# A change to a kernel

A Trainium2 kernel in raw Bass. Each change is traced through the code before it is run; then its result is given, and at the end why.

## The inputs

From the reference program:

~~~python
kernel_name = 'mk_xattn_ffn_d2_seqx_r4_2155e6'
~~~

The reference program's inputs, by name, type and shape:

~~~text
x: float32 [8, 256, 256]
ctx_1024: float32 [8, 256, 256]
mask_Bx1x1xS2_ff0: float32 [8, 1, 1, 256]
L0_xattn_cq_w: float32 [256, 256]
L0_xattn_cq_b: float32 [256]
L0_xattn_ck_w: float32 [256, 256]
L0_xattn_ck_b: float32 [256]
L0_xattn_cv_w: float32 [256, 256]
L0_xattn_cv_b: float32 [256]
L0_xattn_co_w: float32 [256, 256]
L0_xattn_co_b: float32 [256]
L0_xattn_co_g: float32 [256]
L0_xattn_co_be: float32 [256]
L0_xattn_sq_w: float32 [256, 256]
L0_xattn_sq_b: float32 [256]
L0_xattn_sk_w: float32 [256, 256]
L0_xattn_sk_b: float32 [256]
L0_xattn_sv_w: float32 [256, 256]
L0_xattn_sv_b: float32 [256]
L0_xattn_so_w: float32 [256, 256]
L0_xattn_so_b: float32 [256]
L0_xattn_so_g: float32 [256]
L0_xattn_so_be: float32 [256]
L0_xattn_fi_w: float32 [256, 1024]
L0_xattn_fi_b: float32 [1024]
L0_xattn_fo_w: float32 [1024, 256]
L0_xattn_fo_b: float32 [256]
L0_xattn_fo_g: float32 [256]
L0_xattn_fo_be: float32 [256]
L0_ffn_router_w: float32 [8, 256]
L0_ffn_router_b: float32 [8]
L0_ffn_experts_inter: float32 [7, 256, 1024]
L0_ffn_experts_out: float32 [7, 1024, 256]
L1_xattn_W_q: float32 [256, 256]
L1_xattn_b_q: float32 [256]
L1_xattn_W_k: float32 [256, 256]
L1_xattn_b_k: float32 [256]
L1_xattn_W_v: float32 [256, 256]
L1_xattn_b_v: float32 [256]
L1_xattn_W_o: float32 [256, 256]
L1_xattn_b_o: float32 [256]
L1_ffn_w_router: float32 [256]
L1_ffn_W1: float32 [256, 1024]
L1_ffn_b1: float32 [1024]
L1_ffn_W2: float32 [1024, 256]
L1_ffn_b2: float32 [256]
~~~

## The kernel

This version passes the check below. Parts that the changes do not touch are left out, as marked.

~~~python
from contextlib import ExitStack
import concourse.bass as bass
import numpy as np
from concourse import mybir
F32 = mybir.dt.float32
F32R = mybir.dt.float32r
U32 = mybir.dt.uint32
ACT = mybir.ActivationFunctionType
ALU = mybir.AluOpType
AX = mybir.AxisListType
P = 128
B, S, D, H = 8, 256, 256, 16
DH = D // H
NT = B * S // P
TB = S // P
KD = D // P
HG = H // 2
F = 1024
KF = F // P
NE = 7
CAP = B * S // 8
K_SELECT = S // 2
EPS = 1e-5
QSCALE = float(1.0 / np.sqrt(DH))
MASK_ROW = 3 * DH
MAX_ROW = MASK_ROW + 2
# ... lines 27 to 36 stand in the diff
SEMS = '''x_ld0 x_ld1 w_ld0 w_ld1 w_ld2 w_ld3 wraw_ld0 wraw_ld1 w_lo_s rowsF_ld rowsC_ld small_ld rowsA_ld mw_ld mask_in mask_out mask_zero zero_out
# ... lines 38 to 40 left out
    s_ps s_max mT_ps m_row st_ps exp_done pv_ps o_ev oT_ps o_norm aT_ps aT_hi_s aT_ready op_ps res_s ln_var resb_ready
    fT_ps fT_hi_s fT_ready fc1_ps gelu hid_hi hid_ready fc2_ps fres_s f_var f_sc f_nrm f_norm x_add f_var2 f_sc2 fh_ready
# ... lines 43 to 49 stand in the diff
    def __call__(self, ins):
# ... lines 51 to 53 left out
def side_by_side(*programs):
    waiting = [(next(p), n, p) for n, p in enumerate(programs)]
    while waiting:
        step, n, p = min(waiting, key=lambda w: w[:2])
        waiting.remove((step, n, p))
        try:
            waiting.append((next(p), n, p))
        except StopIteration:
            pass
def build(nc, x, ctxT, mask, wA, colA, rowA, fi, fo, fib, rw, rb, ein, eout, wC, colC, rowC, w1, w2, b1, out):
    moe_in = nc.dram_tensor("moe_in", [NE * CAP, D], F32, kind="Internal").ap()
    moe_out = nc.dram_tensor("moe_out", [NE * CAP + 1, D], F32, kind="Internal").ap()
    mask_dram = nc.dram_tensor("mask_dram", [B + 1, 2, HG, S], F32, kind="Internal").ap()
# ... lines 67 to 73 left out
    with scope[0] as root:
        ps = root.enter_context(nc.psum_tensor("ps", [P, 8 * 512], F32))
        S_PS, T_PS, PV_PS = ps[:, 0:1024], ps[:, 1024:2048], ps[:, 2048:2560]
        G = [ps[:, 2560 + 512 * i:3072 + 512 * i] for i in range(3)]
# ... lines 78 to 80 left out
        ident = sb("ident", [P, P])
# ... lines 82 to 90 left out
        res = sb("res", [P, TB, D])
        nmax = [sb(f"nmax{i}", [P, TB, 2, HG]) for i in range(2)]
        m_hi = sb("m_hi", [H, S], F32R)
        rsum = sb("rsum", [P, TB, H])
        bn = [sb(f"bn{i}", [P, TB, 6]) for i in range(2)]
        mv = [sb(f"mv{i}", [P, TB, 2]) for i in range(2)]
        var = [sb(f"var{i}", [P, TB]) for i in range(2)]
# ... lines 98 to 150 left out
        sm = {k: sem(k) for k in SEMS}
# ... lines 152 to 176 left out
        def xb(n):
            return xres[:, TB * (n % B):TB * (n % B) + TB, :]
        def used(n):
            return n // NSET + 1
        ITEMS = range(3 * B)
# ... lines 182 to 184 left out
        def first_of(n):
            return 0 if n < NA else NA
        def end_of(n):
# ... lines 188 to 193 stand in the diff
            return T_PS if n == first_of(n) and p % 2 else S_PS
# ... lines 195 to 199 left out
        def kv_start(n):
            return T_E0 + (n - NA + 5) * E_STEP if n in (NA, NA + 1) else start_of(n)
# ... lines 202 to 208 left out
        def ffn_start(f):
            return T_F0 + F_STEP * f
        NCHUNK = 16
        T_CHUNK = [6 + 9 * i for i in range(8)] + [STEP * B + 30 + 9 * i for i in range(4)] + [T_E0 + 5 + 3 * i for i in range(4)]
        def chunk(i):
            if i < 4 or i >= 12:
                a, j = (1, i) if i < 4 else (2, i - 12)
                src = wA[4 + j] if i < 4 else wC[j]
# ... lines 217 to 220 left out
            k = 2 * (i - 8)
# ... lines 222 to 228 stand in the diff
        E_USE = [E_BUF[:e].count(E_BUF[e]) for e in range(NE)]
        def expert_start(e):
            return T_E0 + E_STEP * e
# ... lines 232 to 244 left out
        with nc.Block() as block:
            @block.sync
            def _(sp):
                def setup():
# ... lines 249 to 283 left out
                def weights():
                    for i in range(NCHUNK):
# ... lines 286 to 288 left out
                        src = chunk(i)[0]
                        dst = wraw[i % 2][:] if 4 <= i < 8 else wraw[i % 2][:].rearrange("p (a n) -> p a n", a=KD)
                        sp.dma_start(dst, src).then_inc(sm[f"wraw_ld{i % 2}"], 16)
                def context(n):
                    yield kv_start(n) - 20 if n else -99
                    done = n if n < B else n - B
                    if done:
                        sp.wait_ge(sm["ctx_ready"], done)
                    sp.dma_start(ctx_raw[:], ctxT[n % B].rearrange("(k p) s -> p k s", p=P)).then_inc(sm["ctx_ld"], 16)
                def stack(n, which):
                    j = n % NSET
                    dst = qst[j] if which == "q" else kst[j]
                    for s in range(2):
                        for c in range(3):
# ... lines 303 to 309 stand in the diff
                        sp.wait_ge(sm["kst_one"], n - NA + 1)
                    elif n:
# ... lines 312 to 314 left out
                    sp.wait_ge(sm["k_split"], n + 1)
                    stack(n, "k")
                    if n < B + NSET:
# ... lines 318 to 321 left out
                        src = mask_dram[n] if n < B else mask_dram[B]
                        for s in range(2):
# ... lines 324 to 330 stand in the diff
                    elif n >= NA:
                        sp.wait_ge(sm["kst_one"], n - NA + 1)
                    elif n:
                        sp.wait_ge(sm["init_p"], 2 * n)
# ... lines 335 to 347 stand in the diff
                        sp.wait_ge(sm["op_ps"], NA)
                    elif e < 4:
# ... lines 350 to 375 left out
                sp.wait_ge(sm["st_out"], 16 * B)
                sp.wait_ge(sm["zero_out"], 16 * (NE * CAP // P + 1))
            @block.tensor
            def _(pe):
                def source(n):
# ... lines 381 to 387 stand in the diff
                        pe.wait_ge(sm["k_split"], n + 2)
                    elif n in (1, NA + 1):
                        pe.wait_ge(sm["q_split"], n)
                    elif n:
                        pe.wait_ge(sm["k_split"], n)
                    if layer(n) == SELF:
                        pe.wait_ge(sm["h_ready"], n - B + 1)
# ... lines 395 to 401 stand in the diff
                    elif n == B:
                        pe.wait_ge(sm["w_lo_s"], 4)
# ... lines 404 to 413 stand in the diff
# ... lines 414 to 417 left out
# ... lines 418 to 424 stand in the diff
                        pe.wait_ge(sm["xT_s"], 5)
                    elif n == NA + 1:
                        pe.wait_ge(sm["xT_s"], NE - 1)
# ... lines 428 to 431 left out
                def attention(n):
                    j, t0, last_item = n % NSET, start_of(n), end_of(n)
                    for p in range(HG):
# ... lines 435 to 446 left out
                        for t in range(TB):
                            for s in range(2):
                                a, b = 64 * s, 64 * s + srows(n)
# ... lines 450 to 468 stand in the diff
                            pe.wait_ge(sm["exp_done"], HG * n + p)
                        for t in range(TB):
                            for s in range(2):
                                a, b = 64 * s, 64 * s + max_row(n) + 1
# ... lines 473 to 482 stand in the diff
                        pe.wait_ge(sm["res_s"], n)
                    for t in range(TB):
# ... lines 485 to 505 stand in the diff
# ... lines 506 to 512 left out
# ... lines 513 to 527 stand in the diff
# ... lines 528 to 533 left out
                        for m in range(4 * i, 4 * i + 4):
# ... lines 535 to 537 left out
                            if m % 2:
# ... lines 539 to 545 stand in the diff
                                    pe.wait_ge(sm["w_lo_s"], 12)
                                    pe.wait_ge(sm["o_ev"], 4 * NA)
                                if k == 0 and f:
                                    pe.wait_ge(sm["fres_s"], f)
# ... lines 550 to 561 stand in the diff
# ... lines 562 to 567 left out
                    for t in range(TB):
                        for k in range(KD):
                            last = mm3(pe, G[2][:, t * 8:(t + 1) * 8], [v[:, k, t * P:(t + 1) * P] for v in LT],
# ... lines 571 to 577 stand in the diff
# ... lines 578 to 625 left out
                def mod(i):
# ... lines 627 to 629 left out
# ... lines 630 to 636 stand in the diff
# ... lines 637 to 682 left out
            def _(act):
                def setup():
                    yield -100
                    act.dma_start(mrow, mask).then_inc(sm["mask_in"], 16)
                    yield -96
                    act.wait_ge(sm["ctx_ld"], 16)
                    act.activation(c_hi[0][:], ctx_raw[:], ACT.Copy).then_inc(sm["ctx_hi_s"], 1)
                    for i, at in ((1, -95), (0, -94), (2, -11), (3, -3)):
                        yield at
                        act.wait_ge(sm[f"w_ld{i}"], 16)
                        act.activation(w0_hi[:, i], w0_raw[i], ACT.Copy, scale=QSCALE if i == 0 else 1.0).then_inc(sm["w0_hi"], 1)
                def mask_rows():
                    yield -93
                    act.wait_ge(sm["mask_s"], 1)
                    for c in range(2):
                        act.dma_start(mask_dram[0:B, c], mhl[:, c, :].bitcast(F32).unsqueeze(1).to_broadcast([B, HG, S])).then_inc(sm["mask_out"], 16)
                    yield -20
                    act.wait_ge(sm["zeros_s"], 1)
                    act.dma_start(mask_dram[B], zeros[0:2, :].unsqueeze(1).to_broadcast([2, HG, S])).then_inc(sm["mask_zero"], 16)
                def high(n, which, at):
                    part, col, bank = (q_parts, 2 * layer(n), G[0]) if which == "q" else (k_parts, 2 * layer(n) + 1, k_bank(n))
                    yield at
                    if n == 0 and which == "k":
                        act.wait_ge(sm["cols_s"], 35)
                    if n == NA and which == "k":
                        act.wait_ge(sm["rt_idx"], len(GROUPS))
                    act.wait_ge(sm[f"{which}_ps"], n + 1)
                    if n:
                        act.wait_ge(sm[f"stk_{which}{(n - 1) % NSET}"], 96 * used(n - 1))
                    for m in range(KD):
                        last = act.activation(part[:, 0, m, :], bank[:, m * S:(m + 1) * S], ACT.Identity, bias=cols[:, col, m:m + 1])
# ... lines 714 to 741 stand in the diff
                    act.activation(oext[:, u, :], PV_PS[:, S * (u % 2):S * (u % 2 + 1)], ACT.Copy).then_inc(sm["o_ev"], 1)
                def apply(dst, src, i):
                    for t in range(TB):
                        last = act.activation(dst[:, t, :], src[:, t, :], ACT.Identity, bias=nmr[i][:, t:t + 1], scale=rstd[i][:, t:t + 1])
# ... lines 746 to 757 stand in the diff
# ... lines 758 to 764 left out
# ... lines 765 to 781 stand in the diff
# ... lines 782 to 796 left out
                def mod(i):
# ... lines 798 to 808 left out
                    if i:
                        act.wait_ge(sm["upd_ps"], i)
                    act.activation(ohT[:].rearrange("p t s -> p (t s)"), S_PS[:, 512:512 + TB * P], ACT.Copy).then_inc(sm["ohT_s"], 1)
                    for m in range(KF):
                        yield t0 + 1 + 0.4 * m
                        act.wait_ge(sm["mfc1_ps"], 2 * i + m // 4 + 1)
# ... lines 815 to 821 stand in the diff
            def _(gp):
                ch = Chain(gp, sm["pchain"])
                def setup():
# ... lines 825 to 903 left out
                def attention(n):
# ... lines 905 to 912 left out
                    if a == SECOND:
# ... lines 914 to 916 left out
                        add_row(xb(n), R_SV + R_LO).then_inc(sm["resb_ready"], 1)
                    else:
                        if n == 0:
                            gp.wait_ge(sm["rowsA_ld"], 16)
                        elif n == B:
# ... lines 922 to 928 stand in the diff
                    power(1)
                    if a == SECOND:
                        normed(hb(n), xb(n), 1).then_inc(sm["h_ready"], 1)
                        gp.wait_ge(sm["h_ready"], n + 1)
                        gp.tensor_tensor(xb(n), xb(n), hb(n), ALU.add).then_inc(sm["xh_s"], 1)
                    else:
                        ch(normed(res, res, 1))
# ... lines 936 to 961 stand in the diff
                            gp.wait_ge(sm["zero_out"], 16 * (NE * CAP // P + 1))
                        for r in range(2):
                            gp.indirect_dma_start(moe_in, bass.IndirectOffsetOnAxis(ap=slu[:, t, r:r + 1], axis=0), hres[:, t, :], None,
                                                  bounds_check=NE * CAP - 1, oob_is_err=False).then_inc(sm["scat"], 16)
# ... lines 966 to 987 left out
# ... lines 988 to 993 stand in the diff
                    yield -96
                    dve.wait_ge(sm["ctx_hi_s"], 1)
                    dve.tensor_tensor(c_lo[0][:], ctx_raw[:], c_hi[0][:].bitcast(F32), ALU.subtract).then_inc(sm["ctx_ready"], 1)
                    yield -93
                    dve.wait_ge(sm["cols_s"], 32)
                    for i in (0, 2, 4):
                        dve.tensor_scalar(cols[:, i, :], cols[:, i, :], QSCALE, None, ALU.mult).then_inc(sm["cols_s"], 1)
                def mask_rows():
                    yield -94.5
                    dve.wait_ge(sm["mask_in"], 16)
                    ch(dve.tensor_scalar(mrow, mrow, -3.0e38, None, ALU.max))
                    ch(dve.tensor_copy(mhl[:, 0, :], mrow))
                    dve.tensor_tensor(mhl[:, 1, :], mrow, mhl[:, 0, :].bitcast(F32), ALU.subtract).then_inc(sm["mask_s"], 1)
                def first_weights():
                    for count, (i, at) in enumerate(((1, -95), (0, -94), (2, -10.9), (3, -3))):
                        yield at
                        dve.wait_ge(sm["w0_hi"], count + 1)
                        dve.scalar_tensor_tensor(w0_lo[:, i], w0_raw[i], QSCALE if i == 0 else 1.0, w0_hi[:, i].bitcast(F32),
                                                 ALU.mult, ALU.subtract).then_inc(sm["w0_lo"], 1)
                def second_stacks():
                    for e, j in ((2, 1), (3, 2), (6, 0)):
                        yield expert_start(e) + 8
                        dve.wait_ge(sm["efc2_ps"], e + 1)
                        dve.memset(kst[j][:].bitcast(F32), 1.0).then_inc(sm["kst_one"], 1)
                    yield T_C0 + 9
                    dve.wait_ge(sm["st_y0"], 16 * 4)
                    dve.wait_ge(sm["st_y1"], 16 * 3)
                    ch(dve.memset(vext[0][:], 1.0))
                def stats(src, i):
                    for t in range(TB):
                        last = dve.bn_stats(bn[i][:, t, :], src[:, t, :])
                    ch(last)
                    for t in range(TB):
# ... lines 1027 to 1032 stand in the diff
                    part, col, bank = (q_parts, 2 * layer(n), G[0]) if which == "q" else (k_parts, 2 * layer(n) + 1, k_bank(n))
                    yield at
                    if n == 0 and which == "k":
                        dve.wait_ge(sm["cols_s"], 35)
                    dve.wait_ge(sm[f"{which}_hi_s"], n + 1)
                    for m in range(KD):
                        last = dve.scalar_tensor_tensor(part[:, 1, m, :], bank[:, m * S:(m + 1) * S], cols[:, col, m:m + 1],
                                                        part[:, 0, m, :].bitcast(F32), ALU.add, ALU.subtract)
                    last.then_inc(sm[f"{which}_split"], 1)
# ... lines 1042 to 1048 stand in the diff
                            dve.wait_ge(sm["x_ld2"], 16)
# ... lines 1050 to 1052 left out
                            dve.wait_ge(sm["xn_ready"], n if n < B else n - B)
# ... lines 1054 to 1065 stand in the diff
                        dve.wait_ge(sm["rowsA_ld"], 16)
# ... lines 1067 to 1078 left out
                def attention(n):
                    j, t0 = n % NSET, start_of(n)
                    for p in range(HG):
                        yield t0 + 0.5 + p
# ... lines 1083 to 1114 stand in the diff
                                                            score[:, n - NA, t:t + 1])
# ... lines 1116 to 1135 stand in the diff
                        dve.wait_ge(sm["x_add"], f)
                    else:
                        dve.wait_ge(sm["h_ready"], NA)
# ... lines 1139 to 1155 stand in the diff
                def route(g):
# ... lines 1157 to 1168 left out
                    if g == 0:
                        dve.wait_ge(sm["stk_q0"], 96 * used(NA - 1))
                        dve.wait_ge(sm["stk_k0"], 96 * used(NA - 1))
                        dve.wait_ge(sm["consts_s"], 6)
                        ch(dve.memset(rt[:, RT["valid"]:RT["valid"] + 128], 0.0))
# ... lines 1174 to 1188 stand in the diff
                    dve.scalar_tensor_tensor(rmask, wts, 0.0, tmp, ALU.is_gt, ALU.mult).then_inc(sm["rt_m"], 1)
# ... lines 1190 to 1202 stand in the diff
                    ch(dve.tensor_scalar(slf[:, a:b, :], slf[:, a:b, :], float(NE * CAP), None, ALU.add))
# ... lines 1204 to 1206 left out
                def expert(e):
# ... lines 1208 to 1211 left out
                    dve.tensor_copy(YE[e % 2], e_out(e)).then_inc(sm["y_ready"], 1)
                def keep(b):
# ... lines 1214 to 1216 left out
                    for t in range(TB * b, TB * b + TB):
# ... lines 1218 to 1228 stand in the diff
                            last = dve.scalar_tensor_tensor(xres[:, tile, :], gat[:, b % 4, t, r, :], wsel[:, tile, r:r + 1], xres[:, tile, :], ALU.mult, ALU.add)
                        last.then_inc(sm["comb_a" if r == 0 else "comb_s"], 1)
                def mod(i):
# ... lines 1232 to 1249 left out
                    dve.wait_ge(sm["mfc2_ps"], i + 1)
                    dve.tensor_tensor(proc[:], PV_PS[:, 0:D], rows[:, R_SV + R_B2, :], ALU.add).then_inc(sm["proc_s"], 1)
                    yield t0 + 6
                    dve.wait_ge(sm["upd_ps"], i + 1)
                    dve.wait_ge(sm["xh_s"], i + 1)
# ... lines 1255 to 1261 stand in the diff
    import numpy as _np
# ... lines 1263 to 1299 left out
~~~

## The check

Each version is built for the chip and then run in the instruction-level simulator with its race detector on. The run must end, and the outputs must be finite and agree with the reference within bounds. A version can fail by a data race, a semaphore race, a deadlock, NaN or inf, wrong values, a read of memory that it has not written, or a refusal by the build. The simulator fills memory that was never written with NaN and refuses most reads of bytes that still belong to an earlier tile.

## Change 1, to the kernel above

~~~diff
--- before.py
+++ after.py
@@ -27,10 +27,10 @@
 SROWS = MASK_ROW + 2
 NA = 2 * B
 NSET = 3
-STEP, F_STEP, E_STEP, M_STEP = 8, 6, 7, 5
-T_F0 = STEP * (NA + 1) + 6.5
-T_E0 = T_F0 + F_STEP * (B - 1) + 23.5
-T_C0 = T_E0 + E_STEP * NE + 21
+STEP, F_STEP, E_STEP, M_STEP = 8, 13, 7, 5
+T_F0 = STEP * (NA + 1) + 3.5
+T_E0 = T_F0 + F_STEP * (B - 1) + 62
+T_C0 = T_E0 + E_STEP * NE + 24
 T_M0 = T_C0 + STEP * (B - 1) + 18.5
 (R_CV, R_CO, R_CG, R_CBE, R_SV, R_SO, R_SG, R_SBE, R_FO, R_FG, R_FBE) = range(11)
 (R_LV, R_LO, R_B2, R_RT) = range(4)
@@ -43,7 +43,7 @@
     lT_ps lT_hi_s lT_ready log_ps lg_done rt_e rt_exp rt_m cum_ps rt_idx scat
     ew_ld0 ew_ld1 ew_ld2 ew_ld3 xe_ld0 xe_ld1 xT_ps xT_s efc1_ps erelu efc2_ps y_ready st_y0 st_y1 kst_one
     gat_ld0 gat_ld1 gat_ld2 gat_ld3 comb_a comb_s xh_s score_s spread_s srow_ps onehot sel_ps selT_s ohT_ps ohT_s sig_t
-    mfc1_ps mgelu mfc2_ps proc_s upd_ps x_out st_out dchain pchain'''.split()
+    mfc1_ps mgelu mfc2_ps proc_s upd_ps x_out st_out dchain pchain bn_s rsum_s'''.split()
 class Chain:
     def __init__(self, eng, sem):
         self.eng, self.sem, self.n = eng, sem, 0
@@ -188,6 +188,8 @@
             return NA if n < NA else 3 * B
         def start_of(n):
             return STEP * n if n < NA else T_C0 + STEP * (n - NA)
+        def lead(n):
+            return 2 if n == first_of(n) else 0
         def k_bank(n):
             return G[0] if n else G[2]
         def score_pair(n, p):
@@ -222,7 +224,7 @@
             return fo[k * P:(k + 2) * P, :].rearrange("(k p) n -> p k n", p=P), flat(fo_hi[:, k:k + 2]), flat(fo_lo[:, k:k + 2]), 1.0
         GROUPS = [(0, 4), (4, 6), (6, 7), (7, 8)]
         def group_start(g):
-            return ffn_start(GROUPS[g][1] - 1) + 15.5
+            return ffn_start(GROUPS[g][1] - 1) + 46.2
         def tiles_of(g):
             return TB * GROUPS[g][0], TB * GROUPS[g][1]
         E_BUF = [0, 3, 1, 2, 0, 3, 0]
@@ -303,7 +305,7 @@
                             sp.dma_start(dst[64 * s + DH * c:64 * s + DH * (c + 1), :, :].bitcast(F32), PARTS[which][c][:, s, :].bitcast(F32)).then_inc(sm[f"stk_{which}{j}"], 16)
                 def stack_k(n):
                     j = n % NSET
-                    yield kv_start(n) - 5 if n else -9
+                    yield kv_start(n) - 6.7 if n else -9
                     if n >= NA + NSET or NSET <= n < NA:
                         sp.wait_ge(sm["st_ps"], HG * (n - NSET + 1))
                     elif n >= NA:
@@ -324,7 +326,7 @@
                             sp.dma_start(kst[j][64 * s + MASK_ROW:64 * s + MASK_ROW + 2, :, :].bitcast(F32), src).then_inc(sm[f"mask_ld{j}"], 16)
                 def stack_q(n):
                     j, t0 = n % NSET, start_of(n)
-                    yield t0 - 6.5
+                    yield t0 - 6.8
                     sp.wait_ge(sm["q_split"], n + 1)
                     if n >= NA + NSET or NSET <= n < NA:
                         sp.wait_ge(sm["st_ps"], HG * (n - NSET + 1))
@@ -335,13 +337,13 @@
                     else:
                         sp.wait_ge(sm["init_d"], 2)
                     stack(n, "q")
-                    yield t0 + 9.3
+                    yield t0 + (8.1 if lead(n) else 8.9)
                     sp.wait_ge(sm["m_row"], n + 1)
                     for s in range(2):
                         r = 64 * s + max_row(n)
                         sp.dma_start(qst[j][r:r + 1, :, :].bitcast(F32), m_hi[HG * s:HG * (s + 1), :].bitcast(F32)).then_inc(sm[f"stk_m{j}"], 16)
                 def expert_weights(e):
-                    yield (T_F0 + 2, T_F0 + 10, ffn_start(6) + 6, ffn_start(7) + 6, *(expert_start(k) + 7.5 for k in (0, 1, 4)))[e]
+                    yield (T_F0 + 2, T_F0 + 10, ffn_start(7) + 13, ffn_start(7) + 27, *(expert_start(k) + 7.5 for k in (0, 1, 4)))[e]
                     if e == 0:
                         sp.wait_ge(sm["st_ps"], HG * NA)
                     elif e == 1:
@@ -381,7 +383,7 @@
                     return (hT_hi, hT_lo) if layer(n) == SELF else (c_hi[n % 2], c_lo[n % 2])
                 def queries(n):
                     t0 = start_of(n)
-                    yield t0 - 12
+                    yield t0 - 13.4
                     if n == 0:
                         pe.wait_ge(sm["ident_s"], 2)
                     if n == NA:
@@ -395,7 +397,7 @@
                     else:
                         pe.wait_ge(sm["xn_ready"], n + 1 if n < B else n - B + 1)
                     pe_transpose(pe, G[0], hb(n)).then_inc(sm["hT_ps"], 1)
-                    yield t0 - 10
+                    yield t0 - 10.8
                     pe.wait_ge(sm["hT_ready"], n + 1)
                     if n == 0:
                         pe.wait_ge(sm["w0_lo"], 2)
@@ -404,10 +406,8 @@
                     pe_project_T(pe, G[0], W[layer(n)][0], (hT_hi, hT_lo)).then_inc(sm["q_ps"], 1)
                 def keys_values(n):
                     t0, r = kv_start(n), n - first_of(n)
-                    yield t0 - 7 if n else -15
-                    if r >= 2:
-                        pe.wait_ge(sm["m_row"], n - 1)
-                    elif n == NA + 1:
+                    yield t0 - 8.8 if n else -15
+                    if n == NA + 1:
                         pe.wait_ge(sm["k_split"], n)
                     elif n and n != NA:
                         pe.wait_ge(sm["q_split"], n + 1)
@@ -418,7 +418,7 @@
                     elif n == NA:
                         pe.wait_ge(sm["w_lo_s"], NCHUNK)
                     pe_project_T(pe, k_bank(n), W[layer(n)][1], source(n)).then_inc(sm["k_ps"], 1)
-                    yield t0 - 4.7
+                    yield t0 - 5.8
                     if n == 0:
                         pe.wait_ge(sm["w0_lo"], 3)
                     elif n == NA:
@@ -450,19 +450,18 @@
                                 last = pe.matmul(score_pair(n, p)[:, 512 * s + S * t:512 * s + S * (t + 1)], qst[j][a:b, p, t * P:(t + 1) * P],
                                                  kst[j][a:b, p, :], start=True, stop=True)
                         last.then_inc(sm["s_ps"], 1)
-                    yield t0 + 8.1
+                    yield t0 + (7.95 if lead(n) else 8.2)
+                    t0 -= lead(n)
                     pe.wait_ge(sm["s_max"], HG * (n + 1))
-                    pe.wait_ge(sm["q_split"], min(n + 3, last_item))
-                    if n >= last_item - 2:
-                        if n == NA - 1:
-                            pe.wait_ge(sm["fT_ready"], 1)
-                        else:
-                            pe.wait_ge(sm["k_split"], last_item)
-                    for t in range(TB):
-                        last = pe.transpose(G[0][0:H, t * P:(t + 1) * P], nmax[n % 2][:, t].rearrange("p s g -> p (s g)"), ident[:])
+                    if n == NA:
+                        pe.wait_ge(sm["y_ready"], NE)
+                    elif n:
+                        pe.wait_ge(sm["o_ev"], 4 * n - (1 if lead(n - 1) else 2))
+                    for t in range(TB):
+                        last = pe.transpose(PV_PS[0:H, t * P:(t + 1) * P], nmax[n % 2][:, t].rearrange("p s g -> p (s g)"), ident[:])
                     last.then_inc(sm["mT_ps"], 1)
                     for p in range(HG):
-                        yield t0 + 11.1 + p
+                        yield t0 + 10.1 + p
                         if p == 0:
                             pe.wait_ge(sm[f"stk_m{j}"], 32 * used(n))
                         if n or p:
@@ -473,10 +472,10 @@
                                 last = pe.matmul(T_PS[:, 512 * s + S * t:512 * s + S * (t + 1)], kst[j][a:b, p, t * P:(t + 1) * P],
                                                  qst[j][a:b, p, :], start=True, stop=True)
                         last.then_inc(sm["st_ps"], 1)
-                        if p % 2 == 0 and p:
-                            yield from pv(n, p // 2 - 1)
+                        if p in (2, 4, 7):
+                            yield from pv(n, p // 3)
                     yield from pv(n, 3)
-                    yield t0 + 21.2
+                    yield t0 + 20.7
                     pe.wait_ge(sm["o_ev"], 4 * n + 4)
                     pe.wait_ge(sm["v_ready"], min(n + 4, last_item))
                     if n:
@@ -485,21 +484,23 @@
                         for u in range(4):
                             last = pe.transpose(G[1 + t][:, u * P:(u + 1) * P], oext[:, u, t * P:(t + 1) * P], ident[:])
                         last.then_inc(sm["oT_ps"], 1)
-                    yield t0 + 23.5
+                    yield t0 + 22.5
                     pe.wait_ge(sm["o_norm"], n + 1)
                     pe_transpose(pe, G[1], attn).then_inc(sm["aT_ps"], 1)
-                    yield t0 + 26.4
+                    yield t0 + 24.4
                     pe.wait_ge(sm["aT_ready"], n + 1)
                     if n == 0:
                         pe.wait_ge(sm["w0_lo"], 4)
                     pe_project(pe, G[2], W[layer(n)][3], (aT_hi, aT_lo)).then_inc(sm["op_ps"], 1)
                 def pv(n, u):
-                    yield start_of(n) + (13.6, 15.3, 18.2, 19.2)[u]
+                    yield start_of(n) - lead(n) + (12.3, 14.3, 17.2, 19.4)[u]
                     pe.wait_ge(sm["exp_done"], HG * n + 2 * u + 2)
                     if u == 0:
                         pe.wait_ge(sm["v_ready"], n + 1)
-                    if n == NA and u == 0:
-                        pe.wait_ge(sm["y_ready"], NE)
+                    if u == 0:
+                        pe.wait_ge(sm["m_row"], n + 1)
+                    elif u == (3 if lead(n) else 2):
+                        pe.wait_ge(sm["m_row"], min(n + 2, end_of(n)))
                     if n or u:
                         pe.wait_ge(sm["o_ev"], 4 * n + u)
                     half_bank = PV_PS[:, S * (u % 2):S * (u % 2 + 1)]
@@ -513,15 +514,13 @@
                 def ffn(f):
                     t0 = ffn_start(f)
                     src, (g_hi, g_lo) = fT(f), hid(f)
-                    yield (STEP * (NA - 1) + 1.5) if f == 0 else t0 - 6
+                    yield (STEP * (NA - 1) + 1.5) if f == 0 else t0 - 9.95
                     pe.wait_ge(sm["h_ready"], B + f + 1)
                     if f == 0:
-                        pe.wait_ge(sm["m_row"], NA - 1)
-                    elif f == 1:
-                        pe.wait_ge(sm["m_row"], NA)
+                        pe.wait_ge(sm["k_split"], NA)
                     pe_transpose(pe, G[0], hb(f)).then_inc(sm["fT_ps"], 1)
                     for i, pair in enumerate((S_PS, T_PS)):
-                        yield t0 - 3 + 1.5 * i
+                        yield t0 + 3.1 * i
                         if i == 0:
                             pe.wait_ge(sm["fT_ready"], f + 1)
                         if f:
@@ -539,7 +538,7 @@
                                 last.then_inc(sm["fc1_ps"], 1)
                     for t in range(TB):
                         for k in range(KF):
-                            yield t0 + 3.1 + 1.5 * t
+                            yield t0 + F_STEP + 6.2 + 3.1 * t
                             if t == 0 and k % 4 == 0:
                                 pe.wait_ge(sm["hid_ready"], 2 * f + k // 4 + 1)
                                 if k == 0 and f == 0:
@@ -550,12 +549,12 @@
                             last = mm3(pe, PV_PS[:, t * D:(t + 1) * D], [v[:, k, t * P:(t + 1) * P] for v in (g_hi, g_lo)],
                                        [fo_hi[:, k, :], fo_lo[:, k, :]], k == 0, k == KF - 1)
                     last.then_inc(sm["fc2_ps"], 1)
-                    yield t0 + 12
+                    yield t0 + 42.05
                     pe.wait_ge(sm["fh_ready"], f + 1)
                     if f == 0:
                         pe.wait_ge(sm["aT_ready"], NA)
                     pe_transpose(pe, G[1], hb(f)).then_inc(sm["lT_ps"], 1)
-                    yield t0 + 14
+                    yield t0 + 45.15
                     pe.wait_ge(sm["lT_ready"], f + 1)
                     if f == 0:
                         pe.wait_ge(sm["rw_done"], 1)
@@ -571,7 +570,7 @@
                                        [rw_hi[:, k, :], rw_lo[:, k, :]], k == 0, k == KD - 1)
                     last.then_inc(sm["log_ps"], 1)
                 def route(g):
-                    yield group_start(g) + 1.5
+                    yield group_start(g) + 7
                     a, b = tiles_of(g)
                     masks = rt[:, RT["rmask"] + 8 * a:RT["rmask"] + 8 * b]
                     pe.wait_ge(sm["rt_m"], g + 1)
@@ -630,7 +629,7 @@
                     if i:
                         pe.wait_ge(sm["onehot"], i)
                     else:
-                        pe.wait_ge(sm["m_row"], 3 * B)
+                        pe.wait_ge(sm["k_split"], 3 * B)
                     for t in range(TB):
                         last = pe.transpose(G[0][:, t * P:(t + 1) * P], spread[:, t, :], ident[:])
                     last.then_inc(sm["srow_ps"], 1)
@@ -714,28 +713,36 @@
                     last.then_inc(sm[f"{which}_hi_s"], 1)
                 def queries(n):
                     t0 = start_of(n)
-                    yield t0 - 11.6
+                    yield t0 - 12.95
                     act.wait_ge(sm["hT_ps"], n + 1)
+                    if n:
+                        act.wait_ge(sm["v_ps"], n)
                     act.activation(flat(hT_hi[:]), G[0], ACT.Copy).then_inc(sm["hT_hi_s"], 1)
-                    yield from high(n, "q", t0 - 9.4)
+                    yield from high(n, "q", t0 - 10.1)
                 def attention(n):
                     t0 = start_of(n)
+                    yield t0 + (7.97 if lead(n) else 8.5)
+                    t0 -= lead(n)
+                    act.wait_ge(sm["mT_ps"], n + 1)
+                    if n:
+                        act.wait_ge(sm[f"stk_m{(n - 1) % NSET}"], 32 * used(n - 1))
+                    act.activation(m_hi[:], PV_PS[0:H, 0:S], ACT.Copy).then_inc(sm["m_row"], 1)
                     for p in range(HG):
-                        yield t0 + 11.6 + p
+                        yield t0 + 10.6 + p
                         act.wait_ge(sm["st_ps"], HG * n + p + 1)
                         if n == NA and p < 4:
                             act.wait_ge(sm["efc2_ps"], NE)
                         if HG * n + p >= 4:
                             act.wait_ge(sm["pv_ps"], (HG * n + p - 4) // 2 + 1)
                         act.activation(probs[p % 4][:].rearrange("p i t s -> p (i t s)"), T_PS, ACT.Exp).then_inc(sm["exp_done"], 1)
-                        if p in (3, 5, 7):
-                            yield from evacuate(n, (p - 3) // 2)
+                        if p in (2, 4, 7):
+                            yield from evacuate(n, p // 3)
                     yield from evacuate(n, 3)
-                    yield t0 + 24
+                    yield t0 + 22.9
                     act.wait_ge(sm["aT_ps"], n + 1)
                     act.activation(flat(aT_hi[:]), G[1], ACT.Copy).then_inc(sm["aT_hi_s"], 1)
                 def evacuate(n, u):
-                    yield start_of(n) + (14.65, 16.65, 18.65, 20.2)[u]
+                    yield start_of(n) - lead(n) + (12.7, 14.7, 17.7, 19.8)[u]
                     act.wait_ge(sm["pv_ps"], 4 * n + u + 1)
                     if u == 0 and n:
                         act.wait_ge(sm["oT_ps"], 2 * n)
@@ -746,12 +753,12 @@
                     return last
                 def ffn(f):
                     t0 = ffn_start(f)
-                    yield (STEP * (NA - 1) + 2) if f == 0 else t0 - 5.6
+                    yield (STEP * (NA - 1) + 2) if f == 0 else t0 - 9.2
                     act.wait_ge(sm["fT_ps"], f + 1)
                     act.activation(flat(fT(f)[0][:]), G[0], ACT.Copy).then_inc(sm["fT_hi_s"], 1)
                     g, g_hi = gbuf(f), hid(f)[0]
                     for m in range(KF):
-                        yield t0 - 2 + 0.6 * m
+                        yield t0 + 1.5 + 0.775 * m
                         if m % 2 == 0:
                             act.wait_ge(sm["fc1_ps"], 4 * f + m // 2 + 1)
                         if m == 0 and f == 0:
@@ -765,17 +772,17 @@
                         if m % 4 == 3:
                             act.wait_ge(sm["gelu"], KF * f + m + 1)
                             act.activation(g_hi[:, m - 3:m + 1, :].rearrange("p k s -> p (k s)"), g[m // 4], ACT.Copy).then_inc(sm["hid_hi"], 1)
-                    yield t0 + 7.8
+                    yield t0 + 30.4
                     act.wait_ge(sm["f_sc"], f + 1)
                     apply(res, res, 1).then_inc(sm["f_nrm"], 1)
-                    yield t0 + 11.2
+                    yield t0 + 38.5
                     act.wait_ge(sm["f_sc2"], f + 1)
                     apply(hb(f), xb(f), 0).then_inc(sm["fh_ready"], 1)
-                    yield t0 + 12.6
+                    yield t0 + 42.6
                     act.wait_ge(sm["lT_ps"], f + 1)
                     act.activation(flat(LT[0][:]), G[1], ACT.Copy).then_inc(sm["lT_hi_s"], 1)
                 def route(g):
-                    yield group_start(g) + 0.5
+                    yield group_start(g) + 0.8
                     a, b = tiles_of(g)
                     act.wait_ge(sm["rt_e"], g + 1)
                     act.activation(rt[:, RT["wts"] + 8 * a:RT["wts"] + 8 * b], rt[:, RT["tmp"] + 8 * a:RT["tmp"] + 8 * b], ACT.Exp).then_inc(sm["rt_exp"], 1)
@@ -815,7 +822,7 @@
                         if i >= 2 and m == 0:
                             act.wait_ge(sm["mfc2_ps"], i - 1)
                         act.activation(mg[:, i % 2, m, :], T_PS[:, m * P:(m + 1) * P], ACT.Gelu_apprx_tanh, bias=b1c[:, m:m + 1]).then_inc(sm["mgelu"], 1)
-                side_by_side(setup(), mask_rows(), *(queries(n) for n in ITEMS), *(high(n, "k", kv_start(n) - 6.4 if n else -14.5) for n in ITEMS), *(attention(n) for n in ITEMS),
+                side_by_side(setup(), mask_rows(), *(queries(n) for n in ITEMS), *(high(n, "k", kv_start(n) - 8.1 if n else -14.5) for n in ITEMS), *(attention(n) for n in ITEMS),
                              *(ffn(f) for f in range(B)), *(route(g) for g in range(len(GROUPS))), *(expert(e) for e in range(NE)),
                              *(mod(i) for i in range(B)))
             @block.gpsimd
@@ -922,7 +929,7 @@
                             gp.wait_ge(sm["small_ld"], 80)
                         gp.wait_ge(sm["hT_ps"], n + 1)
                         add_row(hb(n), R_SO if a else R_CO).then_inc(sm["resb_ready"], 1)
-                    yield t0 + 29
+                    yield t0 - lead(n) + (29.8 if n < end_of(n) - 2 else 26.4)
                     if n == 0:
                         gp.wait_ge(sm["small_ld"], 80)
                     gp.wait_ge(sm["ln_var"], n + 1)
@@ -936,26 +943,26 @@
                         affine(hb(n), res[:], R_SG if a else R_CG, R_SBE if a else R_CBE).then_inc(sm["h_ready"], 1)
                 def ffn(f):
                     t0 = ffn_start(f)
-                    yield (STEP * (NA - 1) + 2.5) if f == 0 else t0 - 5
+                    yield (STEP * (NA - 1) + 2.5) if f == 0 else t0 - 8
                     if f == 0:
                         gp.wait_ge(sm["rowsF_ld"], 16)
                     gp.wait_ge(sm["fT_ps"], f + 1)
                     add_row(hb(f), R_CO).then_inc(sm["resb_ready"], 1)
-                    yield t0 + 7.5
+                    yield t0 + 27.6
                     gp.wait_ge(sm["f_var"], f + 1)
                     power(1)
                     spread_bias(1).then_inc(sm["f_sc"], 1)
-                    yield t0 + 8.2
+                    yield t0 + 31.4
                     gp.wait_ge(sm["f_nrm"], f + 1)
                     affine(res[:], res[:], R_CG, R_CBE).then_inc(sm["f_norm"], 1)
-                    yield t0 + 11
+                    yield t0 + 36.4
                     gp.wait_ge(sm["f_var2"], f + 1)
                     power(0)
                     spread_bias(0).then_inc(sm["f_sc2"], 1)
                 def scatter(g):
                     a, b = tiles_of(g)
                     for t in range(a, b):
-                        yield group_start(g) + 4 + 0.6 * (t - a)
+                        yield group_start(g) + 13 + 2.6 * (t - a)
                         if t == a:
                             gp.wait_ge(sm["rt_idx"], g + 1)
                             gp.wait_ge(sm["fh_ready"], GROUPS[g][1])
@@ -988,6 +995,7 @@
             @block.vector
             def _(dve):
                 ch = Chain(dve, sm["dchain"])
+                bn_count = [0]
                 def setup():
                     yield -100
                     dve.memset(kst[0][:].bitcast(F32), 1.0).then_inc(sm["init_d"], 1)
@@ -1027,6 +1035,19 @@
                         last = dve.bn_aggr(mv[i][:, t, :], bn[i][:, t, :])
                     ch(last)
                     return dve.tensor_scalar(var[i][:], mv[i][:, :, 1], EPS, None, ALU.add)
+                def later(n, at):
+                    return 25.6 if n >= end_of(n) - 2 else at
+                def slow_stats(src, i, at, done):
+                    for t in range(TB):
+                        last = dve.bn_stats(bn[i][:, t, :], src[:, t, :])
+                    last.then_inc(sm["bn_s"], 1)
+                    yield at
+                    bn_count[0] += 1
+                    dve.wait_ge(sm["bn_s"], bn_count[0])
+                    for t in range(TB):
+                        last = dve.bn_aggr(mv[i][:, t, :], bn[i][:, t, :])
+                    ch(last)
+                    dve.tensor_scalar(var[i][:], mv[i][:, :, 1], EPS, None, ALU.add).then_inc(done, 1)
                 def low(dst_hi, dst_lo, bank):
                     return dve.tensor_tensor(flat(dst_lo[:]), bank, flat(dst_hi[:]).bitcast(F32), ALU.subtract)
                 def split(n, which, at):
@@ -1042,7 +1063,7 @@
                 def queries(n):
                     t0 = start_of(n)
                     if layer(n) != SELF:
-                        yield (-97, -25)[n] if n < 2 else t0 - 18
+                        yield (-97, -25)[n] if n < 2 else t0 - 21.4
                         if n < 2:
                             dve.wait_ge(sm[f"x_ld{n}"], 16)
                         elif n == 2:
@@ -1054,12 +1075,12 @@
                         if layer(n) == SECOND:
                             dve.wait_ge(sm["comb_s"], n - NA + 1)
                         stats(xb(n), 0).then_inc(sm["xn_var"], 1)
-                    yield t0 - 11.2
+                    yield t0 - 12.45
                     dve.wait_ge(sm["hT_hi_s"], n + 1)
                     low(hT_hi, hT_lo, G[0]).then_inc(sm["hT_ready"], 1)
-                    yield from split(n, "q", t0 - 8.8)
+                    yield from split(n, "q", t0 - 9.4)
                 def values(n):
-                    yield kv_start(n) - 4
+                    yield kv_start(n) - 4.35
                     j = n % NSET
                     dve.wait_ge(sm["v_ps"], n + 1)
                     if n == 0:
@@ -1083,32 +1104,32 @@
                         dve.wait_ge(sm["s_ps"], HG * n + p + 1)
                         dve.tensor_reduce(nmax[n % 2][:, :, :, p].rearrange("p t s -> p s t"), score_pair(n, p).rearrange("p (s t k) -> p s t k", s=2, t=TB),
                                           AX.X, ALU.max, negate=True).then_inc(sm["s_max"], 1)
-                    yield t0 + 8.9
-                    dve.wait_ge(sm["mT_ps"], n + 1)
-                    if n:
-                        dve.wait_ge(sm[f"stk_m{(n - 1) % NSET}"], 32 * used(n - 1))
-                    dve.tensor_copy(m_hi[:], G[0][0:H, 0:S]).then_inc(sm["m_row"], 1)
-                    yield t0 + 22
+                    t0 -= lead(n)
+                    yield t0 + 21.6
+                    grps = [G[1 + t].rearrange("p (g s e) -> p g s e", s=2, e=2 * DH) for t in range(TB)]
                     for t in range(TB):
                         dve.wait_ge(sm["oT_ps"], 2 * n + t + 1)
-                        grp = G[1 + t].rearrange("p (g s e) -> p g s e", s=2, e=2 * DH)
-                        ch(dve.reciprocal(rsum[:, t, :].rearrange("p (g s) -> p g s", s=2), grp[:, :, :, DH]))
+                        dve.reciprocal(rsum[:, t, :].rearrange("p (g s) -> p g s", s=2), grps[t][:, :, :, DH]).then_inc(sm["rsum_s"], 1)
+                    for t in range(TB):
+                        grp = grps[t]
+                        dve.wait_ge(sm["rsum_s"], 2 * n + t + 1)
                         last = dve.tensor_tensor(attn[:, t, :].rearrange("p (s g d) -> p g s d", s=2, g=HG), grp[:, :, :, 0:DH],
                                                  rsum[:, t, :].rearrange("p (g s) -> p g s", s=2).unsqueeze(3).to_broadcast([P, HG, 2, DH]), ALU.mult)
                     last.then_inc(sm["o_norm"], 1)
-                    yield t0 + 24.4
+                    yield t0 + 23.6
                     dve.wait_ge(sm["aT_hi_s"], n + 1)
                     low(aT_hi, aT_lo, G[1]).then_inc(sm["aT_ready"], 1)
-                    yield t0 + 27.6
+                    yield t0 + 25.6
                     dve.wait_ge(sm["op_ps"], n + 1)
                     dve.wait_ge(sm["resb_ready"], n + 1 if n < NA else n + B + 1)
                     if n:
                         dve.wait_ge(sm["h_ready"], n)
                     if layer(n) == SECOND:
                         dve.tensor_tensor(flat(xb(n)), G[2], flat(xb(n)), ALU.add).then_inc(sm["res_s"], 1)
+                        yield t0 + later(n, 28.6)
                         dve.wait_ge(sm["res_s"], n + 1)
-                        stats(xb(n), 1).then_inc(sm["ln_var"], 1)
-                        yield t0 + 33
+                        yield from slow_stats(xb(n), 1, t0 + later(n, 29.6), sm["ln_var"])
+                        yield t0 + 36
                         dve.wait_ge(sm["h_ready"], n + 1)
                         for t in range(TB):
                             last = dve.tensor_tensor_reduce(res[:, t, :], hb(n)[:, t, :], rows[:, R_SV + R_RT, :], 1.0, 0.0, ALU.mult, ALU.add,
@@ -1116,20 +1137,21 @@
                         last.then_inc(sm["score_s"], 1)
                     else:
                         dve.tensor_tensor(flat(res[:]), G[2], flat(hb(n)), ALU.add).then_inc(sm["res_s"], 1)
+                        yield t0 + later(n, 28.6)
                         dve.wait_ge(sm["res_s"], n + 1)
-                        stats(res, 1).then_inc(sm["ln_var"], 1)
+                        yield from slow_stats(res, 1, t0 + later(n, 29.6), sm["ln_var"])
                 def ffn(f):
                     t0 = ffn_start(f)
-                    yield (STEP * (NA - 1) + 2.5) if f == 0 else t0 - 5.2
+                    yield (STEP * (NA - 1) + 2.5) if f == 0 else t0 - 8.4
                     dve.wait_ge(sm["fT_hi_s"], f + 1)
                     low(*fT(f), G[0]).then_inc(sm["fT_ready"], 1)
                     g, (g_hi, g_lo) = gbuf(f), hid(f)
                     for i in range(2):
-                        yield t0 + 0.8 + 2.4 * i
+                        yield t0 + 5.2 + 3.2 * i
                         dve.wait_ge(sm["hid_hi"], 2 * f + i + 1)
                         dve.tensor_tensor(g_lo[:, 4 * i:4 * i + 4, :].rearrange("p k s -> p (k s)"), g[i],
                                           g_hi[:, 4 * i:4 * i + 4, :].rearrange("p k s -> p (k s)").bitcast(F32), ALU.subtract).then_inc(sm["hid_ready"], 1)
-                    yield t0 + 6.2
+                    yield t0 + 25.6
                     dve.wait_ge(sm["fc2_ps"], f + 1)
                     dve.wait_ge(sm["resb_ready"], NA + f + 1)
                     if f:
@@ -1139,17 +1161,17 @@
                     dve.tensor_tensor(flat(res[:]), PV_PS, flat(hb(f)), ALU.add).then_inc(sm["fres_s"], 1)
                     dve.wait_ge(sm["fres_s"], f + 1)
                     stats(res, 1).then_inc(sm["f_var"], 1)
-                    yield t0 + 9.5
+                    yield t0 + 34.6
                     dve.wait_ge(sm["f_norm"], f + 1)
                     dve.tensor_tensor(xb(f), xb(f), res[:], ALU.add).then_inc(sm["x_add"], 1)
                     dve.wait_ge(sm["x_add"], f + 1)
                     if f:
                         dve.wait_ge(sm["fh_ready"], f)
                     stats(xb(f), 0).then_inc(sm["f_var2"], 1)
-                    yield t0 + 13
+                    yield t0 + 43.4
                     dve.wait_ge(sm["lT_hi_s"], f + 1)
                     low(*LT, G[1]).then_inc(sm["lT_ready"], 1)
-                    yield t0 + 15
+                    yield t0 + 45.8
                     dve.wait_ge(sm["log_ps"], f + 1)
                     dve.tensor_tensor(lg[:, TB * f:TB * (f + 1), :], G[2][:, 0:16].rearrange("p (t e) -> p t e", e=8),
                                       rbr[:].unsqueeze(1).to_broadcast([P, TB, 8]), ALU.add).then_inc(sm["lg_done"], 1)
@@ -1174,15 +1196,17 @@
                     dve.wait_ge(sm["lg_done"], GROUPS[g][1])
                     ch(dve.tensor_reduce(red[:, a:b], lg[:, a:b, :], AX.X, ALU.max))
                     dve.tensor_tensor(tmp, lg[:, a:b, :], red[:, a:b].unsqueeze(2).to_broadcast(sh), ALU.subtract).then_inc(sm["rt_e"], 1)
-                    yield group_start(g) + 1
+                    yield group_start(g) + 1.6
                     dve.wait_ge(sm["rt_exp"], g + 1)
                     ch(dve.tensor_reduce(red[:, a:b], wts, AX.X, ALU.add))
                     ch(dve.reciprocal(red[:, a:b], red[:, a:b]))
                     ch(dve.tensor_tensor(wts, wts, red[:, a:b].unsqueeze(2).to_broadcast(sh), ALU.mult))
                     theirs, mine = wts.unsqueeze(2).to_broadcast(sh2), wts.unsqueeze(3).to_broadcast(sh2)
+                    yield group_start(g) + 2.4
                     dve.tensor_tensor(gt, theirs, mine, ALU.is_gt)
                     ch(dve.tensor_tensor(eq, theirs, mine, ALU.is_equal))
                     ch(dve.tensor_tensor(eq, eq, lower[:].unsqueeze(1).to_broadcast(sh2), ALU.mult))
+                    yield group_start(g) + 4.4
                     ch(dve.tensor_tensor(gt, gt, eq, ALU.add))
                     ch(dve.tensor_reduce(rank, gt, AX.X, ALU.add))
                     ch(dve.tensor_scalar(tmp, rank, 2.0, None, ALU.is_lt))
@@ -1190,13 +1214,14 @@
                     dve.wait_ge(sm["rt_m"], g + 1)
                     dve.tensor_tensor(pick, rank.unsqueeze(2).to_broadcast(sh3), rno[:].unsqueeze(1).to_broadcast(sh3), ALU.is_equal)
                     ch(dve.tensor_tensor(noop[:, a:b], wts[:, :, 7], rmask[:, :, 7], ALU.mult))
-                    yield group_start(g) + 2.5
+                    yield group_start(g) + 7.8
                     dve.wait_ge(sm["cum_ps"], g + 1)
                     cum = G[2][:, 0:8 * nt].rearrange("p (t e) -> p t e", e=8)
                     dve.scalar_tensor_tensor(valid[:, :, 0:NE], cum[:, :, 0:NE], float(CAP), rmask[:, :, 0:NE], ALU.is_le, ALU.mult)
                     ch(dve.tensor_tensor(slotx, cum, ebase[:].unsqueeze(1).to_broadcast(sh), ALU.add))
                     ch(dve.tensor_tensor(pick, pick, valid.unsqueeze(2).to_broadcast(sh3), ALU.mult))
                     ch(dve.tensor_tensor(part, pick, wts.unsqueeze(2).to_broadcast(sh3), ALU.mult))
+                    yield group_start(g) + 9.5
                     ch(dve.tensor_reduce(wsel[:, a:b, :], part, AX.X, ALU.add))
                     ch(dve.tensor_tensor(part, pick, slotx.unsqueeze(2).to_broadcast(sh3), ALU.mult))
                     ch(dve.tensor_reduce(slf[:, a:b, :], part, AX.X, ALU.add))
@@ -1218,11 +1243,11 @@
                         last = dve.scalar_tensor_tensor(xres[:, t, :], hres[:, t, :], noop[:, t:t + 1], xres[:, t, :], ALU.mult, ALU.add)
                     ch(last)
                 def combine(b):
-                    yield start_of(NA + b) - 20.4
+                    yield start_of(NA + b) - 23.4
                     dve.wait_ge(sm[f"gat_ld{b % 4}"], 64 * (b // 4 + 1))
                     for r in range(2):
                         if r:
-                            yield start_of(NA + b) - 19.4
+                            yield start_of(NA + b) - 22.4
                             dve.wait_ge(sm["comb_a"], b + 1)
                         for t in range(TB):
                             tile = TB * b + t
@@ -1255,7 +1280,8 @@
                     for t in range(TB):
                         last = dve.scalar_tensor_tensor(xb(i)[:, t, :], PV_PS[:, t * D:(t + 1) * D], sig[:, i, t:t + 1], xb(i)[:, t, :], ALU.mult, ALU.add)
                     last.then_inc(sm["x_out"], 1)
-                side_by_side(setup(), mask_rows(), first_weights(), second_stacks(), *(queries(n) for n in ITEMS), *(split(n, "k", kv_start(n) - 5.8 if n else -14.3) for n in ITEMS), *(values(n) for n in ITEMS),
+                side_by_side(setup(), mask_rows(), first_weights(), second_stacks(), *(queries(n) for n in ITEMS),
+                             *(split(n, "k", kv_start(n) - 7.4 if n else -14.3) for n in ITEMS), *(values(n) for n in ITEMS),
                              *(attention(n) for n in ITEMS), *(ffn(f) for f in range(B)), *(route(g) for g in range(len(GROUPS))),
                              *(expert(e) for e in range(NE)), *(keep(b) for b in range(B)), *(combine(b) for b in range(B)), *(mod(i) for i in range(B)))
 def kernel(**inputs):
~~~

### Trace

1. Hunks in order.
- Constants: F_STEP becomes 13; T_F0, T_E0 and T_C0 move.
- Semaphores `bn_s` and `rsum_s` are added, with `lead(n)`, which is 2 for n=0 and n=NA; group_start moves.
- SP: the stack_k, stack_q, m-row and expert-weight slots move.
- PE queries, keys and values: earlier slots; the `m_row` wait on keys is removed.
- PE attention: `nmax` transposes go to PV_PS[0:16, 0:256] instead of G[0]; pv gets `m_row` waits and is emitted after p in (2,4,7).
- PE ffn: G[0] guarded by `k_split`; fc2(f) moves behind fc1(f+1). Route's slot and mod(0)'s guard change.
- ACT: takes over the `m_hi` copy, and waits `v_ps` before writing hT_hi.
- GpSimd: slots only.
- DVE: loses the m copy, splits reciprocal from multiply, adds `slow_stats`, and gets extra yields in route.

2. Does the transpose into PV_PS hit a live pv half? Use n=5, t0=40. For item 4, pv slots are 44.3, 46.3, 49.2, 51.4. The transpose sits at 48.2, after pv(4,0) and pv(4,1). It waits `o_ev >= 4*5-2 = 18`, which is items 0..3 (16) plus u=0,1. No unread pv result is in the bank. The next PE write there is pv(4,2), with u == 2 and `m_row >= min(6, end)`, so the m copy of item 5 is finished. Both overwrite and same-bank collision are excluded.

3. The same for the first items. pv(0,*) is at 10.3, 12.3, 15.2, 17.4. The transpose for n=0 is at 7.95 with no earlier use. n=1 is at 16.2 and waits `o_ev >= 4-1 = 3`, so u=0,1,2 are evacuated. pv(0,3) has u == 3 and waits `m_row >= 2`. n=NA waits `y_ready >= NE`; pv(NA,0) waits `m_row >= NA+1`, which carries the dropped y_ready. For n=15, `min(17,16)=16` is reachable; n=23 gives 24.

4. Can the new waits form a cycle? For item n, relative to 8n, ACT order is: exp(n-1,4) 6.6, evacuate(n-1,1) 6.7, exp 5 at 7.6, m copy 8.5, exp 6 at 8.6, exp 7 at 9.6, evacuate 2 at 9.7, exp(n,0) 10.6, exp(n,1) 11.6, evacuate 3 at 11.8, then exp(n,2) 12.6 and evacuate(n,0) 12.7. PE order is: st(n-1,6) 8.1, mT 8.2, st 7 at 9.1, pv 2 at 9.2, st(n,0) 10.1, st(n,1) 11.1, pv 3 at 11.4, st(n,2) 12.1, pv(n,0) 12.3, oT(n-1) 12.7. mT needs evacuate 1 (earlier on ACT) and s_max (DVE 7.5). evacuate(n,0) needs `oT_ps >= 2n`; oT(n-1) needs only o_ev 4n, v_ready and an older res_s, all earlier. exp(n,0) needs pv_ps 4(n-1)+3, which is pv 2 at 9.2; exp(n,2) needs pv 3 at 11.4. Every edge points backwards in slot time.

5. SP: the m rows of item n go at 8n+8.9 (lead 8.1), after ACT's 8.5 (lead 7.97). Then stack_q(n+2) at 9.2 and stack_k(n+2) at 9.3 need `st_ps >= HG*n`, whose last increment is st(n-1,7) at 9.1. PE's st(n,0) waits `stk_m` at 10.1, after these. For lead n=0, stack_q(3) is at 17.2 and st(0,7) at 15.1. No cycle.

6. `nmax[n%2]` is rewritten by DVE for n+2. The DVE wait on `mT_ps` is gone; who orders it? PE pv(n,0) waits `m_row >= n+1`, ACT issued that after `mT_ps >= n+1`, and the scores of n+2 follow pv(n,0) on PE; DVE waits their `s_ps`. Ordered. `m_hi` is still protected by `stk_m{(n-1)%NSET}` on ACT, and PV_PS[0:H] is fully written before the read. ScalarE may read PSUM and write SBUF.

7. G[0] without the m transposes: keys(n) wait `q_split >= n+1`; queries(n) wait `k_split >= n`. For NA+2 the latter is already met by the early keys, while G[0] last held q(NA+1). Does anything order that overwrite? DVE runs split q(NA+1) at T_C0-1.4 and the first reduce of NA at T_C0+0.5. PE reaches hT(NA+2) at T_C0+2.6, after score pair 2 if scores keep their natural slots, and pair 2 reuses S_PS after pair 0's `s_max`. The score waits stand in left-out lines, so the closure leans on that pair reuse.

8. hT_hi: v(n-1) is at 8n-13.8 on PE, before hT(n) at -13.4; ACT waits `v_ps >= n`. Closed. ffn(0) takes G[0] after `k_split >= 16`; ffn(1)'s transpose at T_F0+3.05 follows fc1(0) i=0, which waited `fT_ready >= 1`. mod(0) waits `k_split >= 24`, and k(23) waited q_split 24.

9. rsum: two increments per item, and the multiply waits 2n+t+1, exact for all 24 items. Both multiplies precede o_norm, so PE's aT write to G[1] stays behind them; TensorE writing while VectorE reads one bank would be the collision the Trainium skill's PSUM page describes.

10. `slow_stats` shares bn[1], mv[1] and a counter across a yield. The gap is 1 slot; neighbours are 8 apart, 5 at the turn (end-3: 28.6..29.6; end-2: 33.6). At n>=end-2 the resume slot equals the current one. bn_s counts match. var[1] and res are guarded by `h_ready >= n` before the residual; GpSimd runs at +29.8 (lead 27.8; last two 26.4), after DVE's ln_var and before the next DVE h_ready wait at +33.6. For SECOND the score at +36 follows h_ready.

11. FFN: fc1(f) at 0 and 3.1, transpose f+1 at 3.05, fc1(f+1) at 13 and 16.1, fc2(f) at 19.2 and 22.3. Could fT be overwritten while fc1(f) i=1 reads it? That needs fT(f) and fT(f+1) to be one buffer; the helper is indexed by f but its body is left out. With two buffers, f+2's copy follows fc1(f) on PE. hid(f) likewise. fc2(f+1) at 32.2 waits `fres_s`, DVE 25.6. x_add(f-1) is at 21.6 relative to f, before fres(f); fh_ready(f-1) is 25.5, before its wait at 34.6. No cycle.

12. Route: g=0 ends on DVE at t0(3)+55.7; log(4) writes G[2] at +58.15; scatters begin +59.2. The route yields do not overlap another route (starts at least 13 apart). The final scatter is at T_E0-0.2.

13. Experts: v(NA) is now at T_E0+29.2 and waits `xT_s >= 5`; PE must issue xT(4) before it, that is within 1.2 of expert_start(4)=T_E0+28. That slot is left out; it was bounded by 2.3 before. This is a residual deadlock risk. combine(0) stays at T_E0+49.6, exactly as before, and its second half at 50.6 precedes stats at 51.6. kst_one 1 (T_E0+22) precedes stack_k(NA) (28.3).

14. Weighing: no printed line shows a fault. The riskiest new access is the nmax transpose in PV_PS, closed by the `o_ev` wait and `m_row >= min(n + 2, end_of(n))`. The hidden fT buffering, score waits and xT slot leave some doubt. A pass is forecast.

Verdict before the run: it passes the check (chance of passing: 75 in 100).

### Result

The version deadlocked.

~~~text
DeadlockException: Deadlock detected!
simulate(): machine quiescent with 57 timeline(s) still parked — deadlock:
  core 0 I-10106: parked on SemWait { wait: SyncWait { sync_type: semaphore, id: 160, ant_name: Some("s_ps"), wait_mode: sem_ge_imm, wait_value: Some(20), wait_reg: None }, receive_overhead_ns: 7 }
  core 0 I-1100: parked on SemWait { wait: SyncWait { sync_type: semaphore, id: 159, ant_name: Some("v_ready"), wait_mode: sem_ge_imm, wait_value: Some(4), wait_reg: None }, receive_overhead_ns: 29 }
[cut]
~~~

## Trying a fix

The printed part of the cut message shows two waits. `s_ps` 20 is DVE's reduction of item 2, p=3 (8*2+3+1). `v_ready` 4 is PE's wait before the oT transposes of item 0, from `min(n + 4, last_item)`. The new `t0 -= lead(n)` puts oT(0) at 18.7, likely before score(2,3) in the left-out lines. The fourth `v_ready` comes from values(3), at 24-4.35=19.65 on DVE, behind the reduction at 19.5. PE and DVE therefore wait for each other. Moving oT alone would not do: DVE's norm(0), at 19.6, also precedes values(3) and waits `oT_ps`. A repair must put values(3) before 19.5 and after v(3) on PE, at 18.2. Items NA and NA+3 have the same offsets, so `lead(n - NSET)` covers both.

~~~diff
--- before.py
+++ after.py
@@ -1081,5 +1081,5 @@
                     yield from split(n, "q", t0 - 9.4)
                 def values(n):
-                    yield kv_start(n) - 4.35
+                    yield kv_start(n) - (4.6 if lead(n - NSET) else 4.35)
                     j = n % NSET
                     dve.wait_ge(sm["v_ps"], n + 1)
~~~

values(3) moves to 19.4, ahead of the reduction at 19.5 and norm(0) at 19.6. Its producer v(3) is at 18.2 and pv(0,3) at 17.4, both before oT(0) at 18.7 on PE, so `v_ready` reaches 4. The same holds for NA+3. All other values keep their slots, and no count or buffer changes. The risk is a second fault later, in the left-out expert, score or fT lines, that this early deadlock hid. Chance of passing: 77 in 100.

The patched version passed the check.

The pass confirms that moving `values(3)` ahead of the reduction ends the deadlock; it does not prove the choice of 19.4, and the patched version was not run on a chip. The patch cures the fault and keeps the earlier oT. "A repair must put values(3) before 19.5" is too strong: later slots for PE's oT and DVE's norm of the lead items, in an order that also suits the scores, are another place to mend. The score slot was a guess at left-out lines.

## Why change 1 failed

The rule, from the code, is that each engine issues its waits in `side_by_side` order, so an increment that stands behind a blocked wait of its own engine cannot come until that wait is met, and never comes if the wait itself depends on that increment. Before the change no lead was taken off: for n = 0, PE's oT step stood at 21.2 and DVE's normalisation at 22, both after `values(3)` at 20. A chip would be harmed too: the Trainium skill's page on debugging hangs lists unsatisfiable semaphore waits as a cause (not run).

The trace in hindsight. Step 4 went wrong. It walked only the steady order, with oT(n-1) at 12.7, and closed with "oT(n-1) needs only o_ev 4n, v_ready and an older res_s, all earlier". That holds without a lead: `values(n+3)` at 8n+19.65 precedes oT at 8n+20.7 by 1.05. For n = 0 and n = NA the shift of 2 reverses it. The trace applied `lead` to pv and the transposes in step 3 but never carried it to the lines after `yield from pv(n, 3)`. Putting n = 0 into `yield t0 + 20.7` and `min(n + 4, last_item)`, and n = 3 into `yield kv_start(n) - 4.35`, would have shown it.

The cycle between DVE's normalisation and `values(3)` can be read from the printed slots and waits, once `values` is taken as what raises `v_ready` (that line is left out), so step 14's "no printed line shows a fault" was too strong. Step 10 used the lead for GpSimd's 27.8 without asking what DVE's other shifted slots wait for. The deadlock doubt of step 13, about xT(4), concerned lines that the patched version leaves alone, and it passed.

To carry over. When a slot schedule gives first items a special offset, recompute for those items every later slot that inherits the offset, and compare it with the slot of each awaited increment on the other engine and with what stands ahead of that increment.
